# A change to a kernel

A Trainium2 kernel in Tile for eight cores. Each change is traced through the code before it is run; then its result is given, and at the end why.

## The inputs

From the reference program:

~~~python
kernel_name = 'mk_decoder_postln_d1_seqx_r4_79042a'
~~~

The reference program's inputs, by name, type and shape, before any split over the cores:

~~~text
x: bfloat16 [2, 512, 1024]
ctx_4096: bfloat16 [2, 1024, 1024]
L0_attn_attn_qkvw: bfloat16 [1024, 3072]
L0_attn_attn_qkvb: bfloat16 [3072]
L0_attn_attn_ow: bfloat16 [1024, 1024]
L0_attn_attn_ob: bfloat16 [1024]
L0_xattn_x1_scale: bfloat16 [1]
L0_xattn_x1_zp: bfloat16 [1]
L0_xattn_x2_scale: bfloat16 [1]
L0_xattn_x2_zp: bfloat16 [1]
L0_ffn_W_base: bfloat16 [1024, 1024]
L0_ffn_b_base: bfloat16 [1024]
L0_ffn_W_router: bfloat16 [8, 1024]
L0_ffn_A: bfloat16 [8, 16, 1024]
L0_ffn_B: bfloat16 [8, 1024, 16]
~~~

## The kernel

This version passes the check below. Parts that the changes do not touch are left out, as marked.

~~~python
import concourse.bass as bass
from concourse import mybir
from concourse.masks import make_identity
from concourse.kernels.custom_comms.mesh import (
    tile_mesh_allgather_device,
    tile_mesh_alltoall_device,
)
ALL = ("core_a", "core_b", "hbm")
GROUPS = [list(range(8))]
def input_shard_spec():
    return {
        "x": ("core_a", None, None),
        "ctx_4096": ("core_a", None, None),
        "L0_ffn_W_base": (ALL, None),
        "L0_ffn_A": (None, None, ALL),
        "L0_ffn_B": (None, ALL, None),
    }
dt = mybir.dt
A = mybir.AluOpType
F = mybir.ActivationFunctionType
AX = mybir.AxisListType
E = mybir.EngineType
BF, F32 = dt.bfloat16, dt.float32
# ... lines 24 to 29 stand in the diff
    x = ins["x"][0]
    with (
        tc.sbuf_pool(name="c", bufs=1) as cp,
        tc.sbuf_pool(name="st", bufs=2) as sp,
        tc.sbuf_pool(name="s1", bufs=1) as s1,
        tc.psum_pool(name="misc", bufs=1) as pm,
    ):
        pool_s = tc.psum_pool(name="big", bufs=3)
        pb = pool_s.__enter__()
# ... lines 39 to 42 left out
        def T(shape, dtype, name):
            return cp.tile(shape, dtype, name=name)
# ... lines 45 to 50 left out
        def load_w(eng, t, h):
            k4 = slice(h * 4, h * 4 + 4)
            eng.dma_start(out=w[:, k4, t, :], in_=qw[:, k4, t, bass.ds(own * 256, 256)])
# ... lines 54 to 64 left out
        for i, n in enumerate(("x1_scale", "x1_zp", "x2_scale", "x2_zp")):
            nc.sync.dma_start(
                out=sc[:, i : i + 1],
                in_=ins["L0_xattn_" + n].rearrange("(o c) -> o c", o=1).to_broadcast([128, 1]),
# ... lines 69 to 71 left out
        for t in range(2):
            nc.gpsimd.dma_start(out=qb[:, t, :].unsqueeze(2), in_=qbr[:, t, bass.ds(own * 2, 2), :])
        vb = T([128, 256], BF, "vb")
        nc.sync.dma_start(
# ... lines 76 to 78 left out
            .to_broadcast([128, 256]),
        )
        GW = [T([128, 8, 256], BF, f"GW{i}") for i in range(4)]
        GAB = T([128, 8, 256], BF, "GAB")
        gs = T([128, 1280], BF, "gs")
        nc.sync.dma_start_transpose(
            out=gs[:, 0:1024].rearrange("p (k o) -> p k o", k=8), in_=ins["L0_ffn_W_base"][:, :]
        )
        ident = T([128, 128], BF, "ident")
        make_identity(nc, ident[:])
        ow = T([128, 8, 1024], BF, "ow")
# ... lines 90 to 92 left out
        b8 = T([8, 2, 128], BF, "b8")
# ... lines 94 to 105 left out
        mean = T([128, 128], BF, "mean")
        nc.vector.memset(mean[:], 1.0 / 1024.0)
        sel = T([8, 8, 64], BF, "sel")
# ... lines 109 to 112 left out
        onef = T([128, 1], F32, "onef")
# ... lines 114 to 116 left out
        ya = [
            ctx[:, 4 * u : 4 * u + 4].rearrange("p k n -> p (k n)").rearrange("p (r f) -> p r f", r=8) for u in range(2)
        ]
        pair = T([128, 128], F32, "pair")
# ... lines 121 to 131 left out
        scf = T([128, 4], F32, "scf")
        inv = T([128, 4], F32, "inv")
        ss = T([128, 6], F32, "ss")
# ... lines 135 to 147 left out
        def proj_qk(g):
            ps = [pm.tile([128, 512], F32, name=n) for n in ("m0", "m1")]
# ... lines 150 to 184 left out
        def proj_v(jp):
            ps = pm.tile([128, 2, 256], F32, name=("m0", "m1")[jp])
# ... lines 187 to 208 left out
        def scores(u, g):
            for jp in range(2):
                S = [pb.tile([128, 2, 2, 256], F32, name="S") for _ in range(2)]
                for jj in range(2):
                    for h in range(4):
                        j = jp * 2 + jj
                        r = slice(h * 32, h * 32 + 32)
                        nc.tensor.matmul(
                            S[h // 2][:, h % 2, jj, :],
# ... lines 218 to 222 left out
                for hp in range(2):
                    h0 = g * 4 + hp * 2
                    nc.scalar.activation(
                        out=pT[u][:, h0 : h0 + 2, jp * 2 : jp * 2 + 2, :], in_=S[hp][:], func=F.Exp, scale=SM
                    )
                yield
        def pv(u, g):
            pt = pm.tile([128, 2, 4, 33], F32, name=("m0", "m1")[g ^ u])
            n = 0
            for jp in range(2):
                for hp in range(2):
                    for hh in range(2):
                        for jj in range(2):
                            for qc in range(2):
                                h = hp * 2 + hh
                                j = jp * 2 + jj
                                nc.tensor.matmul(
# ... lines 240 to 244 left out
                                    skip_group_check=True,
                                )
                                n += 1
                    if hp:
                        yield
            rd = sp.tile([128, 2, 4, 1], F32, name="rd")
            nc.vector.reciprocal(out=rd[:], in_=pt[:, :, :, 32:33])
            nc.vector.tensor_tensor(
                out=cn[u][:, g], in0=pt[:, :, :, 0:32], in1=rd[:].to_broadcast([128, 2, 4, 32]), op=A.mult
            )
        def safe_attention(u):
            for g in range(2):
                for h in range(4):
                    for qc in range(2):
                        r = slice(h * 32, h * 32 + 32)
# ... lines 260 to 263 left out
                        mx = sp.tile([128, 1], F32, name="fmx")
                        nc.vector.reduce_max(out=mx[:], in_=S[:], axis=AX.X)
                        nc.vector.tensor_scalar(out=mx[:], in0=mx[:], scalar1=-SM, scalar2=None, op0=A.mult)
                        p = sp.tile([128, 4, 128], BF, name="fp")
                        nc.scalar.activation(
                            out=p[:].rearrange("p j k -> p (j k)"), in_=S[:], func=F.Exp, scale=SM, bias=mx[:]
                        )
                        tp = pc[0].tile([128, 4, 128], BF, name="c00")
                        for j in range(4):
                            nc.tensor.transpose(tp[:, j, :], p[:, j, :], ident[:])
                        fT = sp.tile([128, 4, 128], BF, name="fT")
                        nc.vector.tensor_copy(out=fT[:], in_=tp[:])
                        pt = pc[0].tile([128, 33], F32, name="s0")
                        for j in range(4):
                            nc.tensor.matmul(
                                pt[:], lhsT=fT[:, j, :], rhs=va[:, j, g * 4 + h, :], start=j == 0, stop=j == 3
                            )
                        rd = sp.tile([128, 1], F32, name="frd")
                        nc.vector.reciprocal(out=rd[:], in_=pt[:, 32:33])
                        nc.vector.tensor_scalar(
                            out=cn[u][:, g, qc, h, :], in0=pt[:, 0:32], scalar1=rd[:], scalar2=None, op0=A.mult
                        )
        cc_src = [T([128, 8, 130], BF, f"ccs{u}") for u in range(2)]
        cc_dst = [T([128, 8, 130], BF, f"ccd{u}") for u in range(2)]
# ... lines 288 to 302 stand in the diff
            else:
                n = cc.remote_dma_broadcast_einops(
                    cc_dst[u][:], cc_src[u][:], remote_sem=cc.sems[u], rearrange="R P S F -> S P R F"
                )
                cc.wait_inc(cc.sems[u], n, acquire=[cc_dst[u][:]])
        def exchange_recv(u, eng):
            eng.tensor_copy(
                out=cT[u][:].rearrange("p (s g) t -> p s g t", g=2),
                in_=cc_dst[u][:, bass.ds(bat4, 4), 0:128].rearrange("p s (g t) -> p s g t", g=2),
            )
        def gather(cc, sem, dst, src):
            n = cc.remote_dma_broadcast_einops(dst, src, remote_sem=cc.sems[sem], repeat="R p f -> S p R f")
            cc.wait_inc(cc.sems[sem], n, acquire=[dst])
        ys = {}
        H4 = (slice(0, 4), slice(4, 8))
        def bank_pair(u, shape=(128, 4, 64)):
            return [pc[0].tile(list(shape), F32, name=f"c{u}{h}") for h in range(2)]
        def small(u):
            return pc[0].tile([128, 512], F32, name=f"s{u}")
        def row_means(sums, name):
            pr = T([sums.shape[0], 2, sums.shape[1]], BF, name)
            nc.vector.tensor_scalar(out=sums, in0=sums, scalar1=1.0 / 1024.0, scalar2=None, op0=A.mult)
            nc.vector.tensor_copy(out=pr[:, 0, :], in_=sums)
            nc.vector.tensor_tensor(out=pr[:, 1, :], in0=sums, in1=pr[:, 0, :], op=A.subtract)
            return pr
        def add_means(mp, pr, rhs, **kw):
            n = pr.shape[2]
            for k in range(n):
                for i in range(2):
                    nc.tensor.matmul(
                        mp,
                        lhsT=pr[:, i, k : k + 1].to_broadcast([pr.shape[0], 128]),
                        rhs=rhs[:, k, :],
                        start=kw.get("start", False) and k == 0 and i == 0,
# ... lines 337 to 489 stand in the diff
                            start=False,
# ... lines 491 to 571 stand in the diff
                nc.sync.dma_start(
                    out=orr[u][:, :, h * 512 + c.start : h * 512 + c.stop], in_=ya[u][h * 64 : h * 64 + 64, :, c]
                )
        def run(gen):
            for _ in gen:
                pass
        sq = T([128, 2, 2, 512], BF, "sq")
        def squares(g):
            for t in range(2):
                nc.vector.tensor_tensor(out=sq[:, t, g], in0=qk[t][:, g], in1=qk[t][:, g], op=A.mult)
        def bound_check():
            n2 = pb.tile([128, 64], F32, name="S")
            for n in range(16):
                t, g, j = n // 8, n // 4 % 2, n % 4
                nc.tensor.matmul(
                    n2[:, n * 4 : n * 4 + 4],
                    lhsT=sq[:, t, g, j * 128 : j * 128 + 128],
# ... lines 589 to 594 left out
            nc.vector.tensor_scalar(
                out=big[:], in0=n2[:], scalar1=NORM2_MAX, scalar2=None, op0=A.is_gt, op1=A.add, accum_out=cnt[:]
            )
            nc.vector.tensor_copy(out=cc_src[1][:, :, 128:129], in_=cnt[:].unsqueeze(1).to_broadcast([128, 8, 1]))
        def quantise(k):
            nc.gpsimd.tensor_scalar(
                out=cu[:, k], in0=ctx[:, k], scalar1=inv[:, 2:3], scalar2=scf[:, 3:4], op0=A.mult, op1=A.add
            )
        def unbias(k):
            acc = q2s[:, k : k + 1]
            if k < 5:
                nc.vector.tensor_scalar(
                    out=q2[:, k], in0=cu[:, k], scalar1=ss[:, 3:4], scalar2=None, op0=A.add, op1=A.add, accum_out=acc
# ... lines 608 to 619 stand in the diff
        q2 = T([128, 8, 1024], BF, "q2")
        cu = T([128, 8, 1024], dt.uint8, "cu")
        q2s = T([128, 8], F32, "q2s")
        wrT = T([128, 8, 8], BF, "wrT")
        xo = T([128, 8, 128], BF, "xo")
        with tc.manual_schedule(engines={E.PE, E.Pool, E.DVE, E.Activation}):
            wu = pb.tile([128, 512], F32, name="S")
            for _ in range(8):
                nc.tensor.matmul(wu[:], lhsT=wz[:, 0:128], rhs=wz[:], start=True, stop=True)
            run(proj_qk(0))
            nc.vector.tensor_copy(out=xo[:], in_=xT[:, :, bass.ds(own * 128, 128)])
            nc.vector.tensor_copy(out=sel[:], in_=ident[0:8, 0:8].unsqueeze(2).to_broadcast([8, 8, 64]))
            c1 = tc.collective(
                replica_groups=GROUPS,
                shared_outs=[cc_dst[0][:], cc_dst[1][:], GAB[:], *(g[:] for g in GW)],
                sems=7,
            )
            cc = c1.__enter__()
            def warm(n):
                t = pm.tile([128, 512], F32, name="m0")
                for _ in range(n):
                    nc.tensor.matmul(t[:], lhsT=ident[:], rhs=wz[:], start=True, stop=True)
            quads = [scores(0, 0), scores(1, 0), scores(0, 1), scores(1, 1)]
            def drain(gen, n):
                for _ in range(n):
                    next(gen, None)
# ... lines 646 to 650 left out
            next(quads[0])
            drain(qk1, 5)
            next(quads[0])
            nc.scalar.activation(out=ss[:, 4:5], in_=inv[:, 0:1], func=F.Ln)
            drain(qk1, 6)
            unbias(0)
            next(quads[1])
            drain(qk1, 6)
            next(quads[1])
            drain(v0, 6)
            squares(1)
            unbias(1)
            next(quads[2])
            drain(v0, 3)
            drain(v1, 3)
            unbias(2)
            next(quads[2])
            drain(v1, 6)
            next(quads[3])
            run(pv(0, 0))
            run(pv(0, 1))
            next(quads[3])
            warm(2)
            pack(0)
            exchange_send(0, cc)
            run(pv(1, 0))
            exchange_recv(0, nc.vector)
            bound_check()
            for k in (5, 6, 7):
                unbias(k)
# ... lines 681 to 737 stand in the diff
                safe_attention(u)
# ... lines 739 to 745 stand in the diff
~~~

## The check

Each version is built for the chip and then run in the instruction-level simulator with its race detector on. The run must end, and the outputs must be finite and agree with the reference within bounds. A version can fail by a data race, a semaphore race, a deadlock, NaN or inf, wrong values, a read of memory that it has not written, or a refusal by the build. The simulator fills memory that was never written with NaN and refuses most reads of bytes that still belong to an earlier tile. Tile gives a tile its slot at its first write; tiles of one tag take their slots in the order in which the code first writes them, while other ready work may be reordered; a deadlock over slots is found when the kernel is built. The race detector takes semaphore waits and drains, with what follows from them, as order. Queue order serves between TensorE's matmuls and transposes, except in the row-tile case below; on another engine it does not order a compute instruction's write after an earlier compute instruction's read, whatever the distance. It also counts as data races, when nothing orders them, two engines on one PSUM bank and 32-partition quadrant, reads included; two matmuls from different row tiles of one tiling mode into one bank and quadrant; and two Pool instructions in which different Q7 cores both read or both write the same 16 partitions, the cores being counted from each operand's start partition. A wait on an engine's compute instruction covers its earlier compute instructions. Most reads of SBUF or PSUM bytes last written under another tensor's name are refused, padding included.

## Change 1, to the kernel above

~~~diff
--- before.py
+++ after.py
@@ -24,6 +24,46 @@
 HD = 32
 SM = 1.0 / 32.0**0.5
 NORM2_MAX = 420.0
+class Plan:
+    LAG = 0.13
+    def __init__(self, free):
+        self.free = dict(free)
+        self.ops = []
+    def add(self, eng, cost, fn, *deps, lag=None, tail=0.0, at=0.0):
+        self.ops.append(dict(eng=eng, cost=cost, fn=fn, deps=deps, lag=lag, tail=tail, at=at, out=[]))
+        n = len(self.ops) - 1
+        for d in deps:
+            self.ops[d]["out"].append(n)
+        return n
+    def run(self, filler=None, log=None):
+        ops = self.ops
+        for o in reversed(ops):
+            after = [ops[n]["path"] for n in o["out"]]
+            o["path"] = o["cost"] + max([self.LAG + a for a in after] + [o["tail"]])
+        left = set(range(len(ops)))
+        while left:
+            best = None
+            for n in left:
+                o = ops[n]
+                if any(d in left for d in o["deps"]):
+                    continue
+                ready = o["at"]
+                for d in o["deps"]:
+                    same = ops[d]["eng"] == "pe" and o["eng"] == "pe"
+                    lag = 0.0 if same else self.LAG if ops[d]["lag"] is None else ops[d]["lag"]
+                    ready = max(ready, ops[d]["end"] + lag)
+                start = max(ready, self.free[o["eng"]])
+                key = (start - 0.04 * o["path"], -o["path"])
+                if best is None or key < best[0]:
+                    best = (key, n, start)
+            _, n, start = best
+            o = ops[n]
+            if filler and o["eng"] == "pe":
+                filler(start - self.free["pe"])
+            o["fn"]()
+            o["end"] = start + o["cost"]
+            self.free[o["eng"]] = o["end"]
+            left.remove(n)
 def kernel(tc, ins, outs):
     nc = tc.nc
     out = outs[0]
@@ -288,15 +328,19 @@
         cT = [T([128, 8, 64], BF, f"cT{u}") for u in range(2)]
         for u in range(2):
             nc.vector.memset(cc_src[u][:], 0.0)
-        def pack(u):
-            tp = pm.tile([128, 2, 2, 128], BF, name="m0")
+        def pack_transpose(u):
+            tp = pm.tile([128, 2, 2, 128], BF, name=("m0", "m1")[u])
             for g in range(2):
                 for qc in range(2):
                     nc.tensor.transpose(tp[:, g, qc, :], cn[u][:, g, qc].rearrange("p h d -> p (h d)"), ident[:])
+            return tp
+        def pack_copy(u, tp):
             nc.vector.tensor_copy(
                 out=cc_src[u][:, bass.ds(bat4, 4), 0:128].rearrange("p s (g t) -> p s g t", g=2),
                 in_=tp[:].rearrange("p g c (i t) -> p (c i) g t", i=2),
             )
+        def pack(u):
+            pack_copy(u, pack_transpose(u))
         def exchange_send(u, cc=None):
             if cc is None:
                 tile_mesh_alltoall_device(tc, cc_dst[u][:], cc_src[u][:], replica_groups=GROUPS)
@@ -337,153 +381,204 @@
                         stop=kw.get("stop", False) and k == n - 1 and i == 1,
                         skip_group_check=True,
                     )
-        def ln_stats(ps, u):
-            xs = s1.tile([128, 2, 8, 64], BF, name=f"xp{u}")
-            for h in range(2):
-                nc.scalar.activation(out=xs[:, 1, H4[h]], in_=ps[h][:], func=F.Square)
-                nc.vector.tensor_copy(out=xs[:, 0, H4[h]], in_=ps[h][:])
-            st = small(u)[:, 0:128].rearrange("p (a t) -> p a t", a=2)
-            for kt in range(8):
-                nc.tensor.matmul(st, lhsT=mean[:], rhs=xs[:, :, kt, :], start=kt == 0, stop=kt == 7)
-            return st
-        def ln_apply(ps, st, u, epsap, **kw):
-            m = s1.tile([128, 64], F32, name=f"m{u}")
-            v = s1.tile([128, 64], F32, name=f"vr{u}")
-            nc.scalar.activation(out=v[:], in_=st[:, 0, :], func=F.Square)
-            nc.scalar.copy(out=m[:], in_=st[:, 0, :])
-            nc.vector.tensor_tensor(out=v[:], in0=st[:, 1, :], in1=v[:], op=A.subtract)
-            nc.scalar.activation(out=v[:], in_=v[:], func=F.Ln, bias=epsap, scale=1.0)
-            r = s1.tile([128, 64], F32, name=f"r{u}")
-            nc.scalar.activation(out=r[:], in_=v[:], func=F.Exp, scale=-0.5, **kw)
-            t = s1.tile([128, 8, 64], F32, name=f"t{u}")
-            for h in range(2):
-                nc.vector.tensor_tensor(
-                    out=t[:, H4[h]], in0=ps[h][:], in1=m[:].unsqueeze(1).to_broadcast([128, 4, 64]), op=A.subtract
-                )
-            return t, r[:].unsqueeze(1).to_broadcast([128, 4, 64])
-        def ln_center(ps, sml, u):
-            m = s1.tile([128, 64], F32, name=f"m{u}")
-            nc.scalar.copy(out=m[:], in_=sml[:, 0:64])
-            t = s1.tile([128, 8, 64], F32, name=f"t{u}")
-            xs = s1.tile([128, 8, 64], BF, name=f"xp{u}")
-            for h in range(2):
-                nc.vector.tensor_tensor(
-                    out=t[:, H4[h]], in0=ps[h][:], in1=m[:].unsqueeze(1).to_broadcast([128, 4, 64]), op=A.subtract
-                )
-                nc.scalar.activation(out=xs[:, H4[h]], in_=t[:, H4[h]], func=F.Square)
-            for kt in range(8):
-                nc.tensor.matmul(sml[:, 64:128], lhsT=mean[:], rhs=xs[:, kt, :], start=kt == 0, stop=kt == 7)
-            return t
-        def ln_rstd(sml, u, epsap, **kw):
-            v = s1.tile([128, 64], F32, name=f"vr{u}")
-            nc.scalar.activation(out=v[:], in_=sml[:, 64:128], func=F.Ln, bias=epsap, scale=1.0)
-            r = s1.tile([128, 64], F32, name=f"r{u}")
-            nc.scalar.activation(out=r[:], in_=v[:], func=F.Exp, scale=-0.5, **kw)
-            return r[:].unsqueeze(1).to_broadcast([128, 4, 64])
-        def chain(u):
-            po = bank_pair(u)
-            for h in range(2):
+        def chain(P, u, src, q2_ready=(), w_ready=(), ab_ready=()):
+            D = {}
+            us = slice(u * 64, u * 64 + 64)
+            mm = nc.tensor.matmul
+            act, dve, pe = "act", "dve", "pe"
+            def open_o():
+                D["po"] = bank_pair(u)
+            def resid_o(h):
+                po = D["po"]
                 for jj in range(4):
-                    nc.tensor.matmul(
+                    mm(
                         po[h][:, jj, :],
                         lhsT=ident[:],
-                        rhs=xo[:, h * 4 + jj, u * 64 : u * 64 + 64],
+                        rhs=xo[:, h * 4 + jj, us],
                         start=jj == 0,
                         stop=False,
                         skip_group_check=True,
                     )
-                nc.tensor.matmul(
-                    po[h][:], lhsT=b8[:, 0, :], rhs=sel[:, H4[h], :], start=False, stop=False, skip_group_check=True
-                )
-            yield
-            for h in range(2):
-                for kt in range(8):
+                mm(po[h][:], lhsT=b8[:, 0, :], rhs=sel[:, H4[h], :], start=False, stop=False, skip_group_check=True)
+            def weights(ps, wt, x, h, kts, last):
+                for kt in kts:
                     for jj in range(4):
                         j = h * 4 + jj
-                        nc.tensor.matmul(
-                            po[h][:, jj, :],
-                            lhsT=ow[:, kt, j * 128 : j * 128 + 128],
-                            rhs=cT[u][:, kt, :],
-                            start=False,
-                            stop=kt == 7,
+                        mm(
+                            ps[h][:, jj, :],
+                            lhsT=wt[:, kt, j * 128 : j * 128 + 128],
+                            rhs=x[:, kt, :],
+                            start=last is None and kt == 0 and jj == 0,
+                            stop=kt == last,
                             skip_group_check=True,
                         )
-                    if kt == 3:
-                        yield
-                if h == 0:
-                    yield
-            yield
-            st = ln_stats(po, u)
-            yield
-            t, r = ln_apply(po, st, u, ss[:, 5:6], bias=ss[:, 4:5])
-            yield
-            v = s1.tile([128, 8, 64], F32, name=f"v{u}")
+            rs = []
+            for h in range(2):
+                def f(h=h):
+                    if h == 0:
+                        open_o()
+                    resid_o(h)
+                rs.append(P.add(pe, 0.26, f, *rs))
+            xp = s1.tile([128, 2, 8, 64], BF, name=f"xp{u}")
+            mom = []
+            prev = rs[1]
+            for h in range(2):
+                for k in range(2):
+                    prev = P.add(
+                        pe,
+                        0.53,
+                        lambda h=h, k=k: weights(D["po"], ow, cT[u], h, range(k * 4, k * 4 + 4), 7),
+                        prev,
+                        *src,
+                    )
+                sq = P.add(
+                    act, 0.26, lambda h=h: nc.scalar.activation(out=xp[:, 1, H4[h]], in_=D["po"][h][:], func=F.Square), prev
+                )
+                cp = P.add(dve, 0.33, lambda h=h: nc.vector.tensor_copy(out=xp[:, 0, H4[h]], in_=D["po"][h][:]), sq)
+                mom += [sq, cp]
+            def stats():
+                D["st"] = small(u)[:, 0:128].rearrange("p (a t) -> p a t", a=2)
+                for kt in range(8):
+                    mm(D["st"], lhsT=mean[:], rhs=xp[:, :, kt, :], start=kt == 0, stop=kt == 7)
+            st = P.add(pe, 0.53, stats, *mom, prev, lag=0.2)
+            m = s1.tile([128, 64], F32, name=f"m{u}")
+            v = s1.tile([128, 64], F32, name=f"vr{u}")
+            r = s1.tile([128, 64], F32, name=f"r{u}")
+            t = s1.tile([128, 8, 64], F32, name=f"t{u}")
+            y1 = s1.tile([128, 8, 64], F32, name=f"v{u}")
             q1u = s1.tile([128, 8, 64], dt.uint8, name=f"q1u{u}")
             q1 = s1.tile([128, 8, 64], BF, name=f"q1{u}")
             x1 = s1.tile([128, 8, 64], BF, name=f"x1{u}")
-            for h in H4:
-                nc.vector.tensor_tensor(out=v[:, h], in0=t[:, h], in1=r, op=A.mult)
-            for h in H4:
-                nc.scalar.activation(out=q1u[:, h], in_=v[:, h], func=F.Identity, bias=scf[:, 1:2])
-            for h in H4:
-                nc.vector.tensor_scalar(out=q1[:, h], in0=q1u[:, h], scalar1=ss[:, 2:3], scalar2=None, op0=A.add)
-            nc.scalar.activation(out=x1[:], in_=v[:], func=F.Identity, scale=inv[:, 2:3])
-            yield
-            px = bank_pair(u)
-            sml = small(u)
+            x2 = s1.tile([128, 8, 64], BF, name=f"x2{u}")
+            rb = r[:].unsqueeze(1).to_broadcast([128, 4, 64])
+            mb = m[:].unsqueeze(1).to_broadcast([128, 4, 64])
+            ms = P.add(act, 0.1, lambda: nc.scalar.activation(out=v[:], in_=D["st"][:, 0, :], func=F.Square), st)
+            mc = P.add(act, 0.1, lambda: nc.scalar.copy(out=m[:], in_=D["st"][:, 0, :]), st)
+            va_ = P.add(
+                dve, 0.14, lambda: nc.vector.tensor_tensor(out=v[:], in0=D["st"][:, 1, :], in1=v[:], op=A.subtract), ms, mc
+            )
+            ln = P.add(act, 0.24, lambda: nc.scalar.activation(out=v[:], in_=v[:], func=F.Ln, bias=ss[:, 5:6], scale=1.0), va_)
+            ex = P.add(
+                act, 0.24, lambda: nc.scalar.activation(out=r[:], in_=v[:], func=F.Exp, scale=-0.5, bias=ss[:, 4:5]), ln
+            )
+            qs = []
+            ys_ = []
             for h in range(2):
-                if h:
-                    add_means(sml[:, 0:64], q2m, q1, start=True, stop=True)
+                hs = H4[h]
+                tt = P.add(
+                    dve,
+                    0.34,
+                    lambda h=h: nc.vector.tensor_tensor(out=t[:, H4[h]], in0=D["po"][h][:], in1=mb, op=A.subtract),
+                    mc,
+                )
+                vv = P.add(
+                    dve, 0.34, lambda hs=hs: nc.vector.tensor_tensor(out=y1[:, hs], in0=t[:, hs], in1=rb, op=A.mult), tt, ex
+                )
+                qu = P.add(
+                    act,
+                    0.4,
+                    lambda hs=hs: nc.scalar.activation(out=q1u[:, hs], in_=y1[:, hs], func=F.Identity, bias=scf[:, 1:2]),
+                    vv,
+                )
+                qs.append(
+                    P.add(
+                        dve,
+                        0.27,
+                        lambda hs=hs: nc.vector.tensor_scalar(
+                            out=q1[:, hs], in0=q1u[:, hs], scalar1=ss[:, 2:3], scalar2=None, op0=A.add
+                        ),
+                        qu,
+                    )
+                )
+                ys_.append(vv)
+            xx = P.add(
+                act, 0.61, lambda: nc.scalar.activation(out=x1[:], in_=y1[:], func=F.Identity, scale=inv[:, 2:3]), *ys_
+            )
+            def means():
+                D["sm"] = small(u)
+                add_means(D["sm"][:, 0:64], D["q2m"](), q1, start=True, stop=True)
+            D["q2m"] = lambda: q2m_box[0]
+            def x_part(h, k):
+                if h == 0 and k == 0:
+                    D["px"] = bank_pair(u)
+                weights(D["px"], q2, q1, h, range(k * 4, k * 4 + 4), None)
+            def x_resid(h):
+                for jj in range(4):
+                    mm(
+                        D["px"][h][:, jj, :],
+                        lhsT=ident[:],
+                        rhs=x1[:, h * 4 + jj, :],
+                        start=False,
+                        stop=True,
+                        skip_group_check=True,
+                    )
+            x00 = P.add(pe, 0.53, lambda: x_part(0, 0), qs[0], *q2_ready)
+            x01 = P.add(pe, 0.53, lambda: x_part(0, 1), x00, qs[1])
+            me = P.add(pe, 0.53, means, x01)
+            x10 = P.add(pe, 0.53, lambda: x_part(1, 0), x01)
+            x11 = P.add(pe, 0.53, lambda: x_part(1, 1), x10)
+            xr = [P.add(pe, 0.13, lambda h=h: x_resid(h), (x01, x11)[h], xx) for h in range(2)]
+            mz = s1.tile([128, 64], F32, name=f"mb{u}")
+            xq = s1.tile([128, 8, 64], BF, name=f"xq{u}")
+            mb2 = mz[:].unsqueeze(1).to_broadcast([128, 4, 64])
+            mc = P.add(act, 0.1, lambda: nc.scalar.copy(out=mz[:], in_=D["sm"][:, 0:64]), me)
+            var = ()
+            tts = []
+            for h in range(2):
+                hs = H4[h]
+                tt = P.add(
+                    dve,
+                    0.34,
+                    lambda h=h: nc.vector.tensor_tensor(out=t[:, H4[h]], in0=D["px"][h][:], in1=mb2, op=A.subtract),
+                    mc,
+                    xr[h],
+                )
+                tts.append(tt)
+                sq = P.add(
+                    act, 0.31, lambda hs=hs: nc.scalar.activation(out=xq[:, hs], in_=t[:, hs], func=F.Square), tt
+                )
+                def vsum(h=h):
+                    for kt in range(4 * h, 4 * h + 4):
+                        mm(D["sm"][:, 64:128], lhsT=mean[:], rhs=xq[:, kt, :], start=kt == 0, stop=kt == 7)
+                var = (P.add(pe, 0.13, vsum, sq, *var),)
+            ln = P.add(
+                act,
+                0.2,
+                lambda: nc.scalar.activation(out=v[:], in_=D["sm"][:, 64:128], func=F.Ln, bias=ss[:, 1:2], scale=1.0),
+                *var,
+            )
+            ex = P.add(act, 0.15, lambda: nc.scalar.activation(out=r[:], in_=v[:], func=F.Exp, scale=-0.5), ln)
+            x2s = [
+                P.add(
+                    dve,
+                    0.34,
+                    lambda hs=hs: nc.vector.tensor_tensor(out=x2[:, hs], in0=t[:, hs], in1=rb, op=A.mult),
+                    ex,
+                )
+                for hs in H4
+            ]
+            def piece(j):
+                return D["pf"][j // 2 % 2][j // 4 * 64 : j // 4 * 64 + 64, j % 2 * 128 : j % 2 * 128 + 128]
+            def bias():
+                D["pf"] = bank_pair(u, (128, 256))
+                for j in range(8):
+                    mm(piece(j), lhsT=sel[:, j, :], rhs=b8[:, 1, :], start=j % 2 == 0, stop=False, skip_group_check=True)
+            def logits():
+                D["s3"] = small(u)
                 for kt in range(8):
-                    for jj in range(4):
-                        j = h * 4 + jj
-                        nc.tensor.matmul(
-                            px[h][:, jj, :],
-                            lhsT=q2[:, kt, j * 128 : j * 128 + 128],
-                            rhs=q1[:, kt, :],
-                            start=kt == 0 and jj == 0,
-                            stop=False,
-                            skip_group_check=True,
-                        )
-                for jj in range(4):
-                    nc.tensor.matmul(
-                        px[h][:, jj, :], lhsT=ident[:], rhs=x1[:, h * 4 + jj, :], start=False, stop=True, skip_group_check=True
-                    )
-                if h == 0:
-                    yield
-            yield
-            t = ln_center(px, sml, u)
-            yield
-            r = ln_rstd(sml, u, ss[:, 1:2])
-            yield
-            x2 = s1.tile([128, 8, 64], BF, name=f"x2{u}")
-            for h in H4:
-                nc.vector.tensor_tensor(out=x2[:, h], in0=t[:, h], in1=r, op=A.mult)
-            yield
-            pf = bank_pair(u, (128, 256))
-            def piece(j):
-                return pf[j // 2 % 2][j // 4 * 64 : j // 4 * 64 + 64, j % 2 * 128 : j % 2 * 128 + 128]
-            for j in range(8):
-                nc.tensor.matmul(
-                    piece(j), lhsT=sel[:, j, :], rhs=b8[:, 1, :], start=j % 2 == 0, stop=False, skip_group_check=True
-                )
-            sml = small(u)
-            lgp = sml[0:64, 128:136]
-            php = sml[:, 192:256]
-            cmp_ = sml[:, 256:320]
-            for kt in range(8):
-                nc.tensor.matmul(lgp, lhsT=x2[:, kt, :], rhs=wrT[:, kt, :], start=kt == 0, stop=kt == 7)
-            for kt in range(8):
-                nc.tensor.matmul(php, lhsT=GAB[:, kt, 0:128], rhs=x2[:, kt, :], start=kt == 0, stop=kt == 7)
-            def ffn_bank(c):
-                for j in range(8):
-                    if j // 2 % 2 == c:
-                        nc.tensor.matmul(
-                            piece(j), lhsT=x2[:, j, :], rhs=ident[:], start=False, stop=False, skip_group_check=True
-                        )
+                    mm(D["s3"][0:64, 128:136], lhsT=x2[:, kt, :], rhs=wrT[:, kt, :], start=kt == 0, stop=kt == 7)
+            def lora_in():
                 for kt in range(8):
+                    mm(D["s3"][:, 192:256], lhsT=GAB[:, kt, 0:128], rhs=x2[:, kt, :], start=kt == 0, stop=kt == 7)
+            def ffn(c, kts):
+                pf = D["pf"]
+                if kts[0] == 0:
+                    for j in range(8):
+                        if j // 2 % 2 == c:
+                            mm(piece(j), lhsT=x2[:, j, :], rhs=ident[:], start=False, stop=False, skip_group_check=True)
+                for kt in kts:
                     for h in range(2):
-                        nc.tensor.matmul(
+                        mm(
                             pf[c][h * 64 : h * 64 + 64, :],
                             lhsT=x2[:, kt, :],
                             rhs=GW[kt // 2][:, 4 * h + 2 * c : 4 * h + 2 * c + 2, (kt % 2) * 128 : (kt % 2) * 128 + 128],
@@ -491,81 +586,160 @@
                             stop=False,
                             skip_group_check=True,
                         )
-            ffn_bank(0)
-            phs = sp.tile([128, 64], F32, name="phs")
-            nc.scalar.copy(out=phs[:], in_=php)
-            lgs = sp.tile([64, 8], F32, name="lgs")
-            nc.vector.tensor_copy(out=lgs[:], in_=lgp)
-            m8 = sp.tile([64, 8], F32, name="m8")
-            nc.vector.max(out=m8[:], in_=lgs[:])
-            nm = sp.tile([64, 1], F32, name="nm")
-            nc.vector.tensor_scalar(out=nm[:], in0=m8[:, 0:1], scalar1=-1.0, scalar2=None, op0=A.mult)
-            ex = sp.tile([64, 8], F32, name="ex")
-            nc.scalar.activation(out=ex[:], in_=lgs[:], func=F.Exp, bias=nm[:], scale=1.0)
-            cm = sp.tile([64, 8], F32, name="cm")
-            sm = sp.tile([64, 1], F32, name="sm")
-            nc.vector.scalar_tensor_tensor(
-                out=cm[:], in0=lgs[:], scalar=m8[:, 1:2], in1=ex[:], op0=A.is_ge, op1=A.mult, accum_out=sm[:]
-            )
-            rs = sp.tile([64, 1], F32, name="rs")
-            nc.vector.reciprocal(out=rs[:], in_=sm[:])
-            cmx = sp.tile([64, 8, 16], BF, name="cmx")
-            nc.vector.tensor_scalar(
-                out=cmx[:],
-                in0=cm[:].unsqueeze(2).to_broadcast([64, 8, 16]),
-                scalar1=rs[:],
-                scalar2=None,
-                op0=A.mult,
-            )
-            nc.tensor.matmul(
-                cmp_, lhsT=cmx[:].rearrange("p e r -> p (e r)"), rhs=ident[0:64, 0:64], start=True, stop=True
-            )
-            hw = sp.tile([128, 64], BF, name="hw")
-            nc.vector.tensor_tensor(out=hw[:], in0=cmp_, in1=phs[:], op=A.mult)
-            def lora_bank(c):
+            def lora_out(c):
                 for h in range(2):
-                    nc.tensor.matmul(
-                        pf[c][h * 64 : h * 64 + 64, :],
+                    mm(
+                        D["pf"][c][h * 64 : h * 64 + 64, :],
                         lhsT=hw[:],
                         rhs=GAB[:, 4 * h + 2 * c : 4 * h + 2 * c + 2, 128:256],
                         start=False,
                         stop=True,
                         skip_group_check=True,
                     )
-            yield
-            ffn_bank(1)
-            lora_bank(0)
-            lora_bank(1)
-            yield
-            bn = sp.tile([128, 2, 6], F32, name="bn")
+            bi = P.add(pe, 0.3, bias, *tts)
+            lg = P.add(pe, 0.25, logits, *x2s, bi)
+            ph = P.add(pe, 0.3, lora_in, lg, *ab_ready)
+            fs = []
+            prev = ph
             for c in range(2):
-                nc.vector.bn_stats(out=bn[:, c, :], in_=pf[c][:])
-            mv = sp.tile([128, 2], F32, name="mv")
-            nc.vector.bn_aggr(out=mv[:], in_=bn[:])
-            nc.vector.scalar_tensor_tensor(
-                out=mv[:, 1:2], in0=mv[:, 0:1], scalar=mv[:, 0:1], in1=mv[:, 1:2], op0=A.mult, op1=A.add
-            )
-            me = sml[:, 320:322]
-            nc.tensor.matmul(me, lhsT=pair[:], rhs=mv[:], start=True, stop=True)
-            yield
-            m2 = sp.tile([128, 2], F32, name="m2")
-            nc.vector.tensor_copy(out=m2[:], in_=me)
-            lv = sp.tile([128, 1], F32, name="lv")
-            nc.vector.scalar_tensor_tensor(
-                out=lv[:], in0=m2[:, 0:1], scalar=m2[:, 0:1], in1=m2[:, 1:2], op0=A.mult, op1=A.subtract
-            )
-            nc.scalar.activation(out=lv[:], in_=lv[:], func=F.Ln, bias=ss[:, 5:6], scale=-1.0)
-            r = sp.tile([128, 1], F32, name="r3")
-            nc.scalar.activation(out=r[:], in_=lv[:], func=F.Exp, scale=-0.5)
-            yield
-            nb = sp.tile([128, 1], F32, name="nb")
-            nc.vector.tensor_scalar(out=nb[:], in0=m2[:, 0:1], scalar1=r[:], scalar2=-1.0, op0=A.mult, op1=A.mult)
+                for k in range(2):
+                    prev = P.add(
+                        pe,
+                        0.57 + 0.25 * (k == 0),
+                        lambda c=c, k=k: ffn(c, range(4 * k, 4 * k + 4)),
+                        prev,
+                        *w_ready[2 * k : 2 * k + 2],
+                    )
+                fs.append(prev)
+            phs = s1.tile([128, 64], F32, name=f"phs{u}")
+            lgs = s1.tile([64, 8], F32, name=f"lgs{u}")
+            m8 = s1.tile([64, 8], F32, name=f"m8{u}")
+            nm = s1.tile([64, 1], F32, name=f"nm{u}")
+            ex_ = s1.tile([64, 8], F32, name=f"ex{u}")
+            cm = s1.tile([64, 8], F32, name=f"cm{u}")
+            sm = s1.tile([64, 1], F32, name=f"sm{u}")
+            rs_ = s1.tile([64, 1], F32, name=f"rs{u}")
+            cmx = s1.tile([64, 8, 16], BF, name=f"cmx{u}")
+            hw = s1.tile([128, 64], BF, name=f"hw{u}")
+            n = P.add(dve, 0.07, lambda: nc.vector.tensor_copy(out=lgs[:], in_=D["s3"][0:64, 128:136]), lg, ph)
+            phc = P.add(act, 0.1, lambda: nc.scalar.copy(out=phs[:], in_=D["s3"][:, 192:256]), ph, n)
+            n = P.add(dve, 0.08, lambda: nc.vector.max(out=m8[:], in_=lgs[:]), n)
+            n = P.add(
+                dve,
+                0.07,
+                lambda: nc.vector.tensor_scalar(out=nm[:], in0=m8[:, 0:1], scalar1=-1.0, scalar2=None, op0=A.mult),
+                n,
+            )
+            n = P.add(
+                act, 0.19, lambda: nc.scalar.activation(out=ex_[:], in_=lgs[:], func=F.Exp, bias=nm[:], scale=1.0), n
+            )
+            n = P.add(
+                dve,
+                0.14,
+                lambda: nc.vector.scalar_tensor_tensor(
+                    out=cm[:], in0=lgs[:], scalar=m8[:, 1:2], in1=ex_[:], op0=A.is_ge, op1=A.mult, accum_out=sm[:]
+                ),
+                n,
+            )
+            n = P.add(dve, 0.07, lambda: nc.vector.reciprocal(out=rs_[:], in_=sm[:]), n)
+            n = P.add(
+                dve,
+                0.2,
+                lambda: nc.vector.tensor_scalar(
+                    out=cmx[:],
+                    in0=cm[:].unsqueeze(2).to_broadcast([64, 8, 16]),
+                    scalar1=rs_[:],
+                    scalar2=None,
+                    op0=A.mult,
+                ),
+                n,
+            )
+            n = P.add(
+                pe,
+                0.05,
+                lambda: mm(
+                    D["s3"][:, 256:320],
+                    lhsT=cmx[:].rearrange("p e r -> p (e r)"),
+                    rhs=ident[0:64, 0:64],
+                    start=True,
+                    stop=True,
+                ),
+                n,
+                phc,
+                lag=0.2,
+            )
+            n = P.add(
+                dve,
+                0.14,
+                lambda: nc.vector.tensor_tensor(out=hw[:], in0=D["s3"][:, 256:320], in1=phs[:], op=A.mult),
+                n,
+                phc,
+            )
+            los = [P.add(pe, 0.14, lambda c=c: lora_out(c), n, fs[c], lag=0.2) for c in range(2)]
+            bn = s1.tile([128, 2, 6], F32, name=f"bn{u}")
+            mv = s1.tile([128, 2], F32, name=f"mv{u}")
+            m2 = s1.tile([128, 2], F32, name=f"m2{u}")
+            lv = s1.tile([128, 1], F32, name=f"lv{u}")
+            r3 = s1.tile([128, 1], F32, name=f"r3{u}")
+            nb = s1.tile([128, 1], F32, name=f"nb{u}")
             y = s1.tile([128, 512], BF, name=f"y{u}")
             ys[u] = y[:]
-            nc.vector.tensor_scalar(
-                out=y[:, 0:256], in0=pf[0][:], scalar1=m2[:, 0:1], scalar2=r[:], op0=A.subtract, op1=A.mult
-            )
-            nc.scalar.activation(out=y[:, 256:512], in_=pf[1][:], func=F.Identity, scale=r[:], bias=nb[:])
+            bns = [
+                P.add(dve, 0.33, lambda c=c: nc.vector.bn_stats(out=bn[:, c, :], in_=D["pf"][c][:]), los[c])
+                for c in range(2)
+            ]
+            n = P.add(dve, 0.08, lambda: nc.vector.bn_aggr(out=mv[:], in_=bn[:]), *bns)
+            n = P.add(
+                dve,
+                0.13,
+                lambda: nc.vector.scalar_tensor_tensor(
+                    out=mv[:, 1:2], in0=mv[:, 0:1], scalar=mv[:, 0:1], in1=mv[:, 1:2], op0=A.mult, op1=A.add
+                ),
+                n,
+            )
+            n = P.add(
+                pe, 0.1, lambda: mm(D["s3"][:, 320:322], lhsT=pair[:], rhs=mv[:], start=True, stop=True), n, lag=0.2
+            )
+            n = P.add(dve, 0.07, lambda: nc.vector.tensor_copy(out=m2[:], in_=D["s3"][:, 320:322]), n)
+            n = P.add(
+                dve,
+                0.13,
+                lambda: nc.vector.scalar_tensor_tensor(
+                    out=lv[:], in0=m2[:, 0:1], scalar=m2[:, 0:1], in1=m2[:, 1:2], op0=A.mult, op1=A.subtract
+                ),
+                n,
+            )
+            n = P.add(
+                act, 0.2, lambda: nc.scalar.activation(out=lv[:], in_=lv[:], func=F.Ln, bias=ss[:, 5:6], scale=-1.0), n
+            )
+            n = P.add(act, 0.1, lambda: nc.scalar.activation(out=r3[:], in_=lv[:], func=F.Exp, scale=-0.5), n)
+            b = P.add(
+                dve,
+                0.13,
+                lambda: nc.vector.tensor_scalar(
+                    out=nb[:], in0=m2[:, 0:1], scalar1=r3[:], scalar2=-1.0, op0=A.mult, op1=A.mult
+                ),
+                n,
+            )
+            y0 = P.add(
+                dve,
+                0.45,
+                lambda: nc.vector.tensor_scalar(
+                    out=y[:, 0:256], in0=D["pf"][0][:], scalar1=m2[:, 0:1], scalar2=r3[:], op0=A.subtract, op1=A.mult
+                ),
+                n,
+                b,
+            )
+            y1_ = P.add(
+                act,
+                0.45,
+                lambda: nc.scalar.activation(
+                    out=y[:, 256:512], in_=D["pf"][1][:], func=F.Identity, scale=r3[:], bias=nb[:]
+                ),
+                b,
+            )
+            return y0, y1_
+        q2m_box = []
         orr = out.rearrange("b (i u t) f -> u t (b i) f", i=4, u=2)
         def store(u, c=slice(0, 512)):
             for h in range(2):
@@ -608,12 +782,14 @@
                 )
             else:
                 nc.scalar.activation(out=q2[:, k], in_=cu[:, k], func=F.Identity, bias=ss[:, 3:4], accum_out=acc)
-        def ffn_share():
-            tp = pm.tile([128, 3, 128], BF, name="m0")
+        def share_transpose():
+            tp = pm.tile([128, 3, 128], BF, name="m1")
             nc.tensor.transpose(tp[:, 0, :], am[:], ident[:])
             nc.tensor.transpose(tp[:, 1, :], bm[:].rearrange("o e r -> o (e r)"), ident[:])
             for k in range(8):
                 nc.tensor.transpose(tp[:, 2, k * 8 : k * 8 + 8], wr[:, k * 128 : k * 128 + 128], ident[0:8, 0:8])
+            return tp
+        def share_copy(tp):
             nc.vector.tensor_copy(out=gs[:, 1024:1152], in_=tp[:, 0, :])
             nc.vector.tensor_scalar(out=gs[:, 1152:1280], in0=tp[:, 1, :], scalar1=2.0, scalar2=None, op0=A.mult)
             nc.vector.tensor_copy(out=wrT[:].rearrange("p k e -> p (k e)"), in_=tp[:, 2, 0:64])
@@ -681,57 +857,65 @@
             pool_s.__exit__(None, None, None)
             pool_c = tc.psum_pool(name="chain", bufs=1, reuse_waits="tile")
             pc[0] = pool_c.__enter__()
-            a, b = chain(0), chain(1)
-            next(a)
             run(pv(1, 1))
-            next(a)
-            pack(1)
-            exchange_send(1, cc)
-            exchange_recv(1, nc.gpsimd)
-            unbias(3)
-            drain(a, 3)
-            next(b)
-            next(a)
-            drain(b, 4)
-            next(a)
-            unbias(4)
-            q2m = row_means(q2s[:], "q2m")
-            next(a)
-            ffn_share()
-            gather(cc, 2, GAB[:], gs[:, 1024:1280])
+            P = Plan({"pe": 30.0, "act": 31.2, "dve": 30.7, "pool": 30.0, "sp": 30.0})
+            box = {}
+            def unbias_rest():
+                unbias(4)
+                q2m_box.append(row_means(q2s[:], "q2m"))
+            u3 = P.add("dve", 1.2, lambda: unbias(3))
+            u4 = P.add("dve", 1.7, unbias_rest, u3)
+            def pack_a():
+                box["tp"] = pack_transpose(1)
+            pk = P.add("pe", 0.26, pack_a, at=30.8, tail=40)
+            pk = P.add("dve", 0.33, lambda: pack_copy(1, box["tp"]), pk, tail=40)
+            def swap():
+                exchange_send(1, cc)
+                exchange_recv(1, nc.gpsimd)
+            sw = P.add("pool", 2.4, swap, pk, tail=38)
+            sh = P.add("pe", 0.3, lambda: box.update(sh=share_transpose()), sw)
+            sh = P.add("dve", 0.5, lambda: share_copy(box["sh"]), sh)
+            gab = P.add("pool", 0.1, lambda: gather(cc, 2, GAB[:], gs[:, 1024:1280]), sh, lag=3.5)
+            gw = []
             for i in range(4):
-                gather(cc, 3 + i, GW[i][:], gs[:, 256 * i : 256 * i + 256])
-            c1.__exit__(None, None, None)
-            with tc.collective(replica_groups=GROUPS, shared_outs=ya, sems=5) as cc:
-                next(a)
-                next(b)
-                next(a)
-                next(a)
-                next(b)
-                next(a)
-                next(b)
-                next(a)
-                drain(b, 2)
-                next(a)
-                next(b)
-                next(a)
-                next(b)
-                next(a)
-                next(b)
-                fsum = T([128, 1], F32, "fsum")
+                gw.append(
+                    P.add(
+                        "pool",
+                        0.1,
+                        lambda i=i: gather(cc, 3 + i, GW[i][:], gs[:, 256 * i : 256 * i + 256]),
+                        *((gw or [gab])[-1:]),
+                        lag=5.0,
+                    )
+                )
+            def next_block():
+                c1.__exit__(None, None, None)
+                box["c2"] = tc.collective(replica_groups=GROUPS, shared_outs=ya, sems=5)
+                box["cc"] = box["c2"].__enter__()
+            nb_ = P.add("pool", 0.5, next_block, gw[3])
+            def count():
                 nc.vector.reduce_sum(out=fsum[:], in_=cc_dst[1][:, :, 128], axis=AX.X)
-                tot = pm.tile([1, 1], F32, name="m0")
-                nc.tensor.matmul(tot[:], lhsT=fsum[:], rhs=onef[:], start=True, stop=True)
-                flag = T([1, 1], dt.int32, "flag")
-                nc.vector.tensor_copy(out=flag[:], in_=tot[:])
-                run(a)
-                gather(cc, 0, ya[0], ys[0])
+            def total():
+                box["tot"] = pm.tile([1, 1], F32, name="m1")
+                nc.tensor.matmul(box["tot"][:], lhsT=fsum[:], rhs=onef[:], start=True, stop=True)
+            fsum = T([128, 1], F32, "fsum")
+            flag = T([1, 1], dt.int32, "flag")
+            fl = P.add("dve", 0.1, count, sw, sh)
+            fl = P.add("pe", 0.1, total, fl)
+            fl = P.add("dve", 0.1, lambda: nc.vector.tensor_copy(out=flag[:], in_=box["tot"][:]), fl)
+            out_a = chain(P, 0, (), (u4,), gw, (gab,))
+            out_b = chain(P, 1, (sw,), (u4,), gw, (gab,))
+            def send_a():
+                gather(box["cc"], 0, ya[0], ys[0])
                 store(0)
-                run(b)
-                for i in range(2):
-                    c = slice(256 * i, 256 * i + 256)
-                    gather(cc, 1 + i, ya[1][:, :, c], ys[1][:, c])
-                    store(1, c)
+            def send_b(i):
+                c = slice(256 * i, 256 * i + 256)
+                gather(box["cc"], 1 + i, ya[1][:, :, c], ys[1][:, c])
+                store(1, c)
+            sa = P.add("pool", 0.2, send_a, *out_a, nb_, tail=13)
+            s0 = P.add("pool", 0.1, lambda: send_b(0), out_b[0], nb_, sa, tail=9)
+            P.add("pool", 0.1, lambda: send_b(1), out_b[1], s0, tail=8)
+            P.run(lambda gap: warm(int((gap - 0.15) / 0.263)) if gap > 0.45 else None)
+            box["c2"].__exit__(None, None, None)
             bad = nc.values_load(flag[:], min_val=0, max_val=1 << 20)
         with tc.If(bad > 0):
             for u in range(2):
@@ -739,7 +923,9 @@
                 pack(u)
                 exchange_send(u)
                 exchange_recv(u, nc.vector)
-                run(chain(u))
+                P = Plan({"pe": 0, "act": 0, "dve": 0})
+                chain(P, u, ())
+                P.run()
                 tile_mesh_allgather_device(tc, ya[u], ys[u], "R p f -> S p R f", replica_groups=GROUPS)
                 store(u)
         pool_c.__exit__(None, None, None)
~~~

### Trace

1. Hunks in order.
 - `class Plan`: a host-side list scheduler. It touches no memory and fixes emission order.
 - `pack` is split into `pack_transpose` and `pack_copy`. The PSUM tag becomes `("m0","m1")[u]`.
 - `ln_stats`, `ln_apply`, `ln_center`, `ln_rstd` and the generator `chain` become `chain(P, u, src, ...)`. PSUM tags stay `c{u}0`, `c{u}1`, `s{u}`. SBUF scratch moves from `sp` (bufs=2) to `s1` names per `u`, with new `mb{u}` and `xq{u}`.
 - `ffn_share` is split into `share_transpose` (tag `m1`) and `share_copy`.
 - The main body: the hand interleaving becomes Plan ops. `c1.__exit__` and the second collective move into `next_block`, `tot` takes tag `m1`, and a filler emits `warm` on `m0`.
 - The `If` branch runs a fresh Plan per `u`.

2. Plan mechanics. `add` records integer deps, and a dep index is always lower than the new one, so `reversed(ops)` finds every `path` set. `run` skips an op while `any(d in left ...)`, so each op is emitted after its deps. All engine names used (`pe`, `act`, `dve`, `pool`) are in `free`; the `If` Plan has the three that `chain` uses. Loop lambdas bind `h=h`, `c=c`, `k=k`, `hs=hs`, `i=i`. Rebound names (`sq`, `cp`, `mc`, `ex`, `n`, `tt`) hold op numbers, and no lambda reads them: the tiles are `ex_`, `rs_`, `y1`, `mz`. The local `cp` does not reach `T`, which closes over the kernel's `cp`. Python side closes.

3. Tags `c{u}h`, one buffer each. Is any old tile touched after its successor's first write?
 - `po[0]` is read by `sq`, `cp` and `tt`. `px[0]` is first written in `x00`, which depends on `qs[0]`, then `qu`, `vv` and `tt` of h=0; `vv` also needs `ex`, which descends from the stats over all of `mom`. All `po[0]` accesses are earlier.
 - `px[1]` is first written in `x10`, after `x01`, after `qs[1]`, which follows `tt` of h=1.
 - `pf` opens in `bias`, with deps `*tts`, the last reads of both `px` banks; those depend on `xr`, the last writes.
 No slot cycle on these tags.

4. Tag `s{u}`. `st` is read by `ms`, `mc`, `va_`. `sm` opens in `means`, after `x01`, which follows `va_` through `ln`, `ex`, `vv`. `s3` opens in `logits`, after `x2s`, after the second `ln`, the last read of `sm`. Closed by the deps of `lg`: `*x2s, bi`.

5. Tags `m0` and `m1`. `run(pv(1, 1))` uses index `g ^ u` = 0, so `m0`, and finishes before the Plan. Then only `warm` takes `m0`. On `m1`: `pv(1,0)` earlier, then the pack tile, `share_transpose`, `tot`. The dep line is pack copy, `sw`, `sh` on PE, `sh` on DVE, `count`, `total`. Each reader is emitted before the next first write. The filler cannot split an open `m0` tile.

6. Accumulation bits. The Trainium skill's PSUM page says a first matmul clears the bits of the whole bank in the quadrants it writes.
 - `po`: start only at jj=0 of `resid_o`; `weights` with last=7 gives start False.
 - `px`: last=None gives start at kt=0, jj=0 of each bank, so once in `x_part(h,0)`; kt=4..7 and `x_resid` add.
 - `sm`: `means` ends its group. `vsum` for h=0 does kt 0..3 with a start, for h=1 kt 4..7 with none. Could `means` fall between and clear the partial sum? `vsum` follows `sq`, `tt`, `mc`, `me`, so no.
 - `pf`: starts only in `bias` (j=0, 2, 4, 6, distinct bank and half). `lora_out(c)` waits on `fs[c]`.
 - `s3`: four column ranges, each group finished in its own op.
 Interleaving of chains 0 and 1 uses different banks.

7. Operand values against the old chain. Statistics, `Ln`/`Exp` pairs, uint8 step, centred variance, router and final norm have the same operands and constants. `v`, `r` and `t` are reused: the second writing of `t` needs `xr`, which needs `xx`, which needs both `vv`. The second `r` follows that. `v` is rewritten after the first `ex`. Values agree.

8. Moved producers. `q2` needs `unbias(3)` and `unbias(4)`: `x00` carries `*q2_ready` = `u4`, and `u4` follows `u3`. `q2m_box` is filled in `unbias_rest`; `means` follows `x01`. `cT[1]`: chain 1 weights carry `sw`. `GAB`: `ph` carries `gab`. `GW`: kt 0..3 carry `gw[0:2]`, kt 4..7 carry `gw[2:4]`.

9. `logits` reads `wrT`, written in `share_copy`. Is that a dep of `lg`? No: its deps are `*x2s, bi`, and `ab_ready` is only on `ph`. Emission order must therefore come from the Plan's times. Pack on PE is around 31, its copy on DVE at latest after `u3` and `u4`, about 34. Then `sw` takes 2.4, so `sh` on PE is near 37 and the copy near 38, if neither waits for other work.

10. The other side: chain 0 residuals take 0.52 and weights 2.12 from 30, so PE reaches about 32.9. Square, copy, stats (0.53 plus lag 0.2), `ms`/`mc`, `va_`, `ln`, `ex` reach about 35.9. `vv`, `qu`, `qs` add about 1.4. The four `x_part` ops take 2.1. Then `xr`, `tt`, `sq`, `vsum`, `ln`, `ex`, `x2` add over 2. So `lg` cannot start much before 41 or 42.

11. Step 9 used a late bound. The copy's path, about 40.9 from tail=40, gives key 31.19 - 1.63 = 29.56, against roughly 29.5 for `u3`; `u4` afterwards has a later start and a smaller path bonus, so the pack copy loses at most to `u3`. It then ends near 32.3, `sw` near 34.8 and `share_copy` near 39. The path bonus of `lg` and `sh` is about 0.8 each, so it cannot reverse a gap of several units. `share_copy` is emitted before `lg` of either chain. In the `If`, `wrT` is long written. The missing dep closes by the schedule.

12. Collectives. Semaphores 0..6 in the first: exchanges 0 and 1, `GAB` 2, `GW` 3..6, of `sems=7`. `next_block` follows `gw[3]`, so no gather uses `cc` after the exit. In the second, 0 for `ya[0]`, 1 and 2 for halves of `ya[1]`, of 5. `send_a` and `send_b` depend on `nb_`. `send_b(0)` reads `y[:,0:256]` after `out_b[0]`, `send_b(1)` the rest after `out_b[1]`. Reads of `GAB` and `GW` may now precede the exit; `exchange_recv(0, nc.vector)` is likewise ordered by the `acquire` in `wait_inc`, before the exit. All cores emit the same order, so no cross-core inversion appears.

13. `flag` is written from `tot` inside the Plan and loaded after `box["c2"].__exit__`. `count` depends on `sw`, so `cc_dst[1]` has been received.

14. Space and legality. `sp` pairs become `s1` pairs of equal size; growth is 2 × (256 + 1024) = 2,560 bytes per partition. The full total cannot be formed from the printed lines. Pool gets no PSUM operand, and no DVE op takes two PSUM tensors: `va_` pairs PSUM with `v`, `hw` pairs PSUM with `phs`.

15. Weighing. Slots, groups and producers are ordered by deps, with one gap: `wrT`, closed by the Plan's times with several units of margin. That is the riskiest access; `share_copy(box["sh"])` is emitted ahead of `logits`. The remaining risk is the collective entry and exit and the SBUF total. The forecast is a pass.

Verdict before the run: it passes the check (chance of passing: 85 in 100).

### Result

The version passed the check.

## Why change 1 passed

A near version deadlocked:

~~~text
concourse.bass_interp.DeadlockException: Deadlock detected!
Tile m0_1161 (needed by I-1162, InstMatmult from kernel.py::817) is waiting for a slot of tag 'm0' (without tag= or offset=, a tile's tag is its name) of pool 'misc' (bufs=1); all of that tag's slots are held by m0_1158.
If the tiles on a line above must be live at the same time, raise bufs= for their tag or give some of them another tag.
Core 0, ins I-1163, InstMatmult from kernel.py::817 deadlocked waiting for instruction I-1162, InstMatmult from kernel.py::817 to start in instruction I-1163
[cut]
~~~

From that version to this one:

~~~diff
--- before.py
+++ after.py
@@ -330,5 +330,5 @@
             nc.vector.memset(cc_src[u][:], 0.0)
         def pack_transpose(u):
-            tp = pm.tile([128, 2, 2, 128], BF, name="m0")
+            tp = pm.tile([128, 2, 2, 128], BF, name=("m0", "m1")[u])
             for g in range(2):
                 for qc in range(2):
@@ -784,5 +784,5 @@
                 nc.scalar.activation(out=q2[:, k], in_=cu[:, k], func=F.Identity, bias=ss[:, 3:4], accum_out=acc)
         def share_transpose():
-            tp = pm.tile([128, 3, 128], BF, name="m0")
+            tp = pm.tile([128, 3, 128], BF, name="m1")
             nc.tensor.transpose(tp[:, 0, :], am[:], ident[:])
             nc.tensor.transpose(tp[:, 1, :], bm[:].rearrange("o e r -> o (e r)"), ident[:])
@@ -896,5 +896,5 @@
                 nc.vector.reduce_sum(out=fsum[:], in_=cc_dst[1][:, :, 128], axis=AX.X)
             def total():
-                box["tot"] = pm.tile([1, 1], F32, name="m0")
+                box["tot"] = pm.tile([1, 1], F32, name="m1")
                 nc.tensor.matmul(box["tot"][:], lhsT=fsum[:], rhs=onef[:], start=True, stop=True)
             fsum = T([128, 1], F32, "fsum")
~~~

The easiest place to break was the filler. `P.run(lambda gap: warm(...))` may emit `warm` just before any PE op, so also between a PE op that fills a PSUM tile and the DVE op that reads it. `warm` takes `name="m0"` in pool `misc`, which has `bufs=1`.

The near version also gave the pack, share and `tot` tiles tag `m0`. Its message has `m0_1161`, needed by I-1162, waiting while `m0_1158` holds the slot. Counting from the hunk headers, the named source line is `warm`'s matmul; I-1163, the next matmul from that line, waits behind I-1162. The holder is not named. That leaves one of the three changed tiles, with `warm` emitted before its reader (`pack_copy`, `share_copy` or the `flag` copy): the only other `m0` tiles first written inside the Plan are `warm`'s own, which have no reader. How the cycle then closes is not printed.

Here `("m0", "m1")[u]` and the two `name="m1"` edits leave `m0` to the filler alone inside the Plan, and `warm`'s tile has no reader. The `m1` tiles follow one another through deps: pack copy, `sw`, `sh` on PE, `sh` on DVE, `count`, `total`. Deciding rule: with one slot in a tag, a tile gets that slot at its first write, and tiles of one tag take it in the order in which the code first writes them. It comes from the stated check; the message shows only the wait for the slot.

On a chip. No chip run of this version is shown, and a pass in the simulator leaves that open.

The trace in hindsight. Step 5 decided it: "Then only `warm` takes `m0`", and each `m1` reader precedes the next first write. That is the difference from the near version.

Step 11 is false in one place: "about 40.9 from tail=40". That tail gives 0.33 + 40 = 40.33. The 40.86 comes from `sw`: 2.4 + 38 = 40.4, plus 0.13 and 0.33. The key 29.56 still stands. Step 10 has a slip in its sum: 30 + 0.52 + 2.12 is 32.64, not 32.9; the margin before `lg` stays at several units.

Step 15 ranks `wrT` as riskiest; the near run shows that the `m0` filler was a real break. The pass settles, for the simulator, the collective entry and exit and the SBUF total, the latter of which rested partly on left-out lines. It also agrees with the estimated order of `share_copy` before `logits`.

To carry over. When a scheduler may insert filler work between a tile's writer and its reader, check that the filler's single-slot PSUM tag is used by no tile that can be open at that point, and that dependencies carry every other tile of a shared tag past its last reader.
